# Reworked prologue: weight scales from row sums of magnitudes taken on the Scalar engine, and group-norm statistics in three image batches

A Trainium2 kernel in raw Bass, reviewed for correctness before it was run.

## The reference

~~~python
import numpy as np
import jax
import jax.numpy as jnp
def _softmax(x, axis=-1):
    return jax.nn.softmax(x, axis=axis)
def _gelu(x):
    return jax.nn.gelu(x, approximate=True)
def _silu(x):
    return jax.nn.silu(x)
def _sigmoid(x):
    return jax.nn.sigmoid(x)
def _layernorm(x, axis=-1, eps=1e-05):
    m = jnp.mean(x, axis=axis, keepdims=True)
    v = jnp.var(x, axis=axis, keepdims=True)
    return (x - m) / jnp.sqrt(v + eps)
def _scatter_add(tgt, idx, src, axis=0):
    return tgt.at[idx].add(src)
def _segment_sum(src, seg, n):
    return jax.ops.segment_sum(src, seg, n)
kernel_name = 'mk_conv_preact_d1_conv_nchw256_r2_446599'
def setup_inputs(seed: int=0):
    np.random.seed(seed)
    _w = jnp.asarray
    def _rec_inputs():
        import jax
        import jax.numpy as jnp
        _gk = jax.random.key(seed)
        x = 7.22e-05 + 1 * jax.random.normal(jax.random.fold_in(_gk, 1), (8, 128, 32, 32), jnp.float32)
        return x
    x = _rec_inputs()
    def _L0_conv_setup():
        import jax, jax.numpy as jnp
        import numpy as np
        from jax import lax
        B, C, H, W = (8, 128, 32, 32)
        def _conv1d(x, w, b):
            y = lax.conv_general_dilated(x, w, (1,), ((1, 1),), dimension_numbers=('NCH', 'OIH', 'NCH'))
            return y + b[None, :, None]
        def _gru_step(x, h, wih, whh):
            gi = x @ wih.T
            gh = h @ whh.T
            ir, iz, i_n = jnp.split(gi, 3, axis=-1)
            hr, hz, h_n = jnp.split(gh, 3, axis=-1)
            r = jax.nn.sigmoid(ir + hr)
            z = jax.nn.sigmoid(iz + hz)
            n = jnp.tanh(i_n + r * h_n)
            return (1.0 - z) * n + z * h
        def _direction(xs, wih, whh, cw, cb):
            T, b, c, L = xs.shape
            def step(h, xr):
                xi = xr.transpose(0, 2, 1).reshape(b * L, c)
                out = _gru_step(xi, h, wih, whh)
                ctx = out.reshape(b, L, c).transpose(0, 2, 1)
                h_new = jnp.tanh(_conv1d(ctx, cw, cb)).transpose(0, 2, 1).reshape(b * L, c)
                return (h_new, ctx)
            h0 = jnp.zeros((b * L, c), xs.dtype)
            _, ctxs = lax.scan(step, h0, xs)
            return ctxs
        key = jax.random.key(seed)
        ks = jax.random.split(key, 20)
        s = 1.0 / np.sqrt(C)
        d = {'x': jax.random.normal(ks[0], (B, C, H, W), jnp.float32)}
        names = ['d', 'u', 'l', 'r']
        for i, nm in enumerate(names):
            d[f'wih_{nm}'] = jax.random.normal(ks[1 + 4 * i], (3 * C, C), jnp.float32) * s
            d[f'whh_{nm}'] = jax.random.normal(ks[2 + 4 * i], (3 * C, C), jnp.float32) * s
            d[f'cw_{nm}'] = jax.random.normal(ks[3 + 4 * i], (C, C, 3), jnp.float32) * s
            d[f'cb_{nm}'] = jnp.zeros((C,), jnp.float32)
        d['w_comb'] = jax.random.normal(ks[17], (C, 4 * C), jnp.float32) * (1.0 / np.sqrt(4 * C))
        d['b_comb'] = jnp.zeros((C,), jnp.float32)
        return d
    _L0_conv_all = _L0_conv_setup()
    _L0_conv_in = {k: v for k, v in _L0_conv_all.items() if k in ('wih_d', 'whh_d', 'cw_d', 'cb_d', 'wih_u', 'whh_u', 'cw_u', 'cb_u', 'wih_l', 'whh_l', 'cw_l', 'cb_l', 'wih_r', 'whh_r', 'cw_r', 'cb_r', 'w_comb', 'b_comb')}
    del _L0_conv_all
    return {'x': x, 'L0_conv_wih_d': _L0_conv_in['wih_d'], 'L0_conv_whh_d': _L0_conv_in['whh_d'], 'L0_conv_cw_d': _L0_conv_in['cw_d'], 'L0_conv_cb_d': _L0_conv_in['cb_d'], 'L0_conv_wih_u': _L0_conv_in['wih_u'], 'L0_conv_whh_u': _L0_conv_in['whh_u'], 'L0_conv_cw_u': _L0_conv_in['cw_u'], 'L0_conv_cb_u': _L0_conv_in['cb_u'], 'L0_conv_wih_l': _L0_conv_in['wih_l'], 'L0_conv_whh_l': _L0_conv_in['whh_l'], 'L0_conv_cw_l': _L0_conv_in['cw_l'], 'L0_conv_cb_l': _L0_conv_in['cb_l'], 'L0_conv_wih_r': _L0_conv_in['wih_r'], 'L0_conv_whh_r': _L0_conv_in['whh_r'], 'L0_conv_cw_r': _L0_conv_in['cw_r'], 'L0_conv_cb_r': _L0_conv_in['cb_r'], 'L0_conv_w_comb': _L0_conv_in['w_comb'], 'L0_conv_b_comb': _L0_conv_in['b_comb']}
def reference(x, L0_conv_wih_d, L0_conv_whh_d, L0_conv_cw_d, L0_conv_cb_d, L0_conv_wih_u, L0_conv_whh_u, L0_conv_cw_u, L0_conv_cb_u, L0_conv_wih_l, L0_conv_whh_l, L0_conv_cw_l, L0_conv_cb_l, L0_conv_wih_r, L0_conv_whh_r, L0_conv_cw_r, L0_conv_cb_r, L0_conv_w_comb, L0_conv_b_comb):
    import jax
    import jax.numpy as jnp
    def _L0_conv_ref(x, wih_d, whh_d, cw_d, cb_d, wih_u, whh_u, cw_u, cb_u, wih_l, whh_l, cw_l, cb_l, wih_r, whh_r, cw_r, cb_r, w_comb, b_comb):
        import jax, jax.numpy as jnp
        import numpy as np
        from jax import lax
        B, C, H, W = (8, 128, 32, 32)
        def _conv1d(x, w, b):
            y = lax.conv_general_dilated(x, w, (1,), ((1, 1),), dimension_numbers=('NCH', 'OIH', 'NCH'))
            return y + b[None, :, None]
        def _gru_step(x, h, wih, whh):
            gi = x @ wih.T
            gh = h @ whh.T
            ir, iz, i_n = jnp.split(gi, 3, axis=-1)
            hr, hz, h_n = jnp.split(gh, 3, axis=-1)
            r = jax.nn.sigmoid(ir + hr)
            z = jax.nn.sigmoid(iz + hz)
            n = jnp.tanh(i_n + r * h_n)
            return (1.0 - z) * n + z * h
        def _direction(xs, wih, whh, cw, cb):
            T, b, c, L = xs.shape
            def step(h, xr):
                xi = xr.transpose(0, 2, 1).reshape(b * L, c)
                out = _gru_step(xi, h, wih, whh)
                ctx = out.reshape(b, L, c).transpose(0, 2, 1)
                h_new = jnp.tanh(_conv1d(ctx, cw, cb)).transpose(0, 2, 1).reshape(b * L, c)
                return (h_new, ctx)
            h0 = jnp.zeros((b * L, c), xs.dtype)
            _, ctxs = lax.scan(step, h0, xs)
            return ctxs
        b, c, h, w = x.shape
        xs_h = x.transpose(2, 0, 1, 3)
        ctx_above = _direction(xs_h, wih_d, whh_d, cw_d, cb_d).transpose(1, 2, 0, 3)
        ctx_below = _direction(xs_h[::-1], wih_u, whh_u, cw_u, cb_u)[::-1].transpose(1, 2, 0, 3)
        xs_w = x.transpose(3, 0, 1, 2)
        _unused_left = _direction(xs_w, wih_l, whh_l, cw_l, cb_l)
        ctx_left = _direction(xs_w[::-1], wih_r, whh_r, cw_r, cb_r)[::-1].transpose(1, 2, 3, 0)
        ctx_right = jnp.zeros_like(ctx_left)
        context_map = jnp.concatenate([ctx_above, ctx_below, ctx_left, ctx_right], axis=1)
        out = jnp.einsum('bchw,oc->bohw', context_map, w_comb) + b_comb[None, :, None, None]
        return out
    def _gn(v, G=32, eps=1e-05):
        B_, C_, H_, W_ = v.shape
        g = v.reshape(B_, G, C_ // G, H_, W_)
        m = jnp.mean(g, axis=(2, 3, 4), keepdims=True)
        s = jnp.var(g, axis=(2, 3, 4), keepdims=True)
        return ((g - m) / jnp.sqrt(s + eps)).reshape(v.shape)
    def _ln_c(v, eps=1e-06):
        m = jnp.mean(v, axis=1, keepdims=True)
        s = jnp.var(v, axis=1, keepdims=True)
        return (v - m) / jnp.sqrt(s + eps)
    def _ln_t(v, eps=1e-05):
        m = jnp.mean(v, axis=-1, keepdims=True)
        s = jnp.var(v, axis=-1, keepdims=True)
        return (v - m) / jnp.sqrt(s + eps)
    def _to_tokens(v):
        B_, C_, H_, W_ = v.shape
        return v.reshape(B_, C_, H_ * W_).transpose(0, 2, 1)
    def _from_tokens(t, like):
        B_, C_, H_, W_ = like.shape
        return t.transpose(0, 2, 1).reshape(B_, C_, H_, W_)
    x = x + _L0_conv_ref(_gn(x), L0_conv_wih_d, L0_conv_whh_d, L0_conv_cw_d, L0_conv_cb_d, L0_conv_wih_u, L0_conv_whh_u, L0_conv_cw_u, L0_conv_cb_u, L0_conv_wih_l, L0_conv_whh_l, L0_conv_cw_l, L0_conv_cb_l, L0_conv_wih_r, L0_conv_whh_r, L0_conv_cw_r, L0_conv_cb_r, L0_conv_w_comb, L0_conv_b_comb)
    return x
_drawn_inputs = setup_inputs
def setup_inputs(seed=0):
    import zlib
    import numpy as np
    out = dict(_drawn_inputs(seed))
    spreads = {'L0_conv_cb_d': (0.0, 0.1),
     'L0_conv_cb_u': (0.0, 0.272),
     'L0_conv_cb_l': (0.0, 0.1),
     'L0_conv_cb_r': (0.0, 0.1),
     'L0_conv_b_comb': (0.0, 0.1)}
    factors = {}
    for name, (base, spread) in spreads.items():
        noise = np.random.default_rng([zlib.crc32(name.encode()), seed]).standard_normal(out[name].shape)
        drawn = base * np.exp(spread * noise) if base else spread * noise
        out[name] = jnp.asarray(drawn.astype(out[name].dtype))
    for name, factor in factors.items():
        out[name] = (out[name] * factor).astype(out[name].dtype)
    return out
~~~

## The kernel before

This version passed the check below.

~~~python
import concourse.bass as bass
import concourse.mybir as mybir
B, C, H, W = 8, 128, 32, 32
GROUPS = 32
GROUP_C = C // GROUPS
LINE = W
STEPS = H
COLS = B * LINE
PAD = LINE + 2
SPACE = H * W
DIRS = 3
GATES = 3
TAPS = 3
DIR_BLOCKS = 2 * GATES + TAPS
BLOCKS = DIRS * DIR_BLOCKS + DIRS
SETS = 2 * DIRS + 1
EPS = 1e-5
ACT_SCALE = 512.0
W_TOP = 2.0 ** 14
LEAST_MAX = 2.0 ** -100
HI, LO = 0, 1
OUT_COLS = 512
CHUNK_ROWS = OUT_COLS // W
CHUNKS_B = SPACE // OUT_COLS
RING = 4
HALF_B = B // 2
def build(nc, x_d, w_d, bias_d, out_d):
    from contextlib import ExitStack
    f32, f16, i32 = mybir.dt.float32, mybir.dt.float16, mybir.dt.int32
    ALU, ACT, AX = mybir.AluOpType, mybir.ActivationFunctionType, mybir.AxisListType
    with ExitStack() as ctx:
        def sb(name, shape, dt):
            return ctx.enter_context(nc.sbuf_tensor(name, shape, dt))
        def sem(name):
            return ctx.enter_context(nc.semaphore(name))
        def per_dir(name):
            return [sem(f"{name}_{k}") for k in range(DIRS)]
        ctx_store = [sb(f"ctx_store_{k}", [C, 2, STEPS, B, PAD], f16) for k in range(DIRS)]
        x_rows = sb("x_rows", [C, 2, H, B, W], f16)
        x_col = sb("x_col", [C, 2, B, H], f16)
        x32 = sb("x32", [C, B, H, W], f32)
        w_parts = sb("w_parts", [C, 2, BLOCKS, C], f16)
        rz = [sb(f"rz_{k}", [C, 2, COLS], f32) for k in range(DIRS)]
        npre = [sb(f"npre_{k}", [C, COLS], f32) for k in range(DIRS)]
        nval = [sb(f"nval_{k}", [C, COLS], f32) for k in range(DIRS)]
        hval = [sb(f"hval_{k}", [C, COLS], f32) for k in range(DIRS)]
        context = [sb(f"context_{k}", [C, B, PAD], f32) for k in range(DIRS)]
        h_parts = [sb(f"h_parts_{k}", [C, 2, COLS], f16) for k in range(DIRS)]
        biases = sb("biases", [C, DIRS + 1], f32)
        absmax = sb("absmax", [C, SETS], f32)
        allmax = sb("allmax", [C, SETS], f32)
        pow2 = sb("pow2", [C, SETS], f32)
        w_scale = sb("w_scale", [C, SETS], f32)
        descale = sb("descale", [C, SETS], f32)
        group_avg = sb("group_avg", [C, C], f32)
        stats = sb("stats", [C, B, CHUNKS_B, 6], f32)
        meanvar = sb("meanvar", [C, B, 2], f32)
        gmean = sb("gmean", [C, B], f32)
        dev = sb("dev", [C, B], f32)
        gvar = sb("gvar", [C, B], f32)
        minus_half = sb("minus_half", [C, B], f32)
        inv_std = sb("inv_std", [C, B], f32)
        x_scale = sb("x_scale", [C, B], f32)
        x_norm = ctx_store[0][:].rearrange("p a t b l -> p (a t b l)")[:, 0:2 * B * SPACE] \
            .bitcast(f32).rearrange("p (b h w) -> p b h w", b=B, h=H)
        w32 = ctx_store[1][:].rearrange("p a t b l -> p (a t b l)")[:, 0:2 * BLOCKS * C] \
            .bitcast(f32).rearrange("p (n c) -> p n c", n=BLOCKS)
        y_sb = x_rows[:].rearrange("p a h b w -> p (a h b w)").bitcast(f32) \
            .rearrange("p (n s) -> p n s", n=B * CHUNKS_B)
        def bank(name):
            return ctx.enter_context(nc.psum_tensor(name, [C, 512], f32))
        rz_bank = [bank(f"rz_bank_{k}") for k in range(DIRS)]
        n_bank = [bank(f"n_bank_{k}") for k in range(DIRS)]
        conv_bank = [bank(f"conv_bank_{i}") for i in range(2)]
        y_bank = [rz_bank[0], n_bank[0], rz_bank[1], n_bank[1]]
        w_loaded = per_dir("w_loaded")
        bias_loaded = sem("bias_loaded")
        x_loaded = [sem(f"x_loaded_{b}") for b in range(B)]
        pool_built = sem("pool_built")
        sides_zero = sem("sides_zero")
        stats_done = sem("stats_done")
        aggr_done = sem("aggr_done")
        mean_avg = sem("mean_avg")
        dve_chain = sem("dve_chain")
        spread_done = sem("spread_done")
        var_avg = sem("var_avg")
        var_eps = sem("var_eps")
        pow_done = sem("pow_done")
        x_normed = sem("x_normed")
        x_hi_done = sem("x_hi_done")
        x_lo_pool = sem("x_lo_pool")
        x_lo_dve = sem("x_lo_dve")
        x_col_done = sem("x_col_done")
        max_done = sem("max_done")
        allmax_done = sem("allmax_done")
        scale_done = sem("scale_done")
        w_scaled = sem("w_scaled")
        w_hi_done = sem("w_hi_done")
        w_lo_done = sem("w_lo_done")
        rz_ready = per_dir("rz_ready")
        n_ready = per_dir("n_ready")
        conv_ready = per_dir("conv_ready")
        sig_done = per_dir("sig_done")
        rh_done = per_dir("rh_done")
        npre_done = per_dir("npre_done")
        n_done = per_dir("n_done")
        zn_done = per_dir("zn_done")
        ctx_done = per_dir("ctx_done")
        ctx_hi_done = per_dir("ctx_hi_done")
        ctx_lo_done = per_dir("ctx_lo_done")
        h_done = per_dir("h_done")
        h_hi_done = per_dir("h_hi_done")
        h_lo_done = per_dir("h_lo_done")
        y_ready = sem("y_ready")
        y_biased = sem("y_biased")
        y_summed = sem("y_summed")
        y_stored = sem("y_stored")
        def line(k, step):
            return step if k == 0 else step * -1 + (STEPS - 1)
        def lagged(t, j, lag):
            return (j - lag) % DIRS, t + (j - lag) // DIRS
        def exists(step, last=STEPS - 1):
            return not isinstance(step, int) or 0 <= step <= last
        def is_first(step):
            return isinstance(step, int) and step == 0
        def blocks(eng, block):
            for t in (0, 1):
                for j in range(DIRS):
                    block(t, j)
            with eng.Fori(2, STEPS - 1) as t:
                for j in range(DIRS):
                    block(t, j)
            for t in (STEPS - 1, STEPS):
                for j in range(DIRS):
                    block(t, j)
        def ahead(eng, *operands):
            for x in operands:
                if isinstance(x, int):
                    continue
                if isinstance(x, bass.AP):
                    eng.lower_ap(x)
                else:
                    eng.compute_val(x)
        def context_lines(k, s, part):
            return ctx_store[k][:, part, line(k, s), :, :].rearrange("p b l -> p (b l)")
        def w_block(part, k, n):
            return w_parts[:, part, k * DIR_BLOCKS + n, :]
        def gate_scale(k):
            return descale[:, k:k + 1]
        def conv_scale(k):
            return descale[:, DIRS + k:DIRS + k + 1]
        block = ctx.enter_context(nc.Block())
        @block.sync
        def _(sp):
            for b in range(B):
                if b < DIRS:
                    lo, hi = b * DIR_BLOCKS, (b + 1) * DIR_BLOCKS if b < DIRS - 1 else BLOCKS
                    sp.dma_start(w32[:, lo:hi, :], w_d[:, lo * C:hi * C].rearrange("p (n c) -> p n c", c=C)) \
                        .then_inc(w_loaded[b], 16)
                sp.dma_start(x32[:, b, :, :], x_d[b, :, :, :]).then_inc(x_loaded[b], 16)
            sp.dma_start(biases[:], bias_d).then_inc(bias_loaded, 16)
            for c in range(B * CHUNKS_B):
                b, part = divmod(c, CHUNKS_B)
                sp.wait_ge(y_summed, c + 1)
                sp.dma_start(out_d[b, :, part * CHUNK_ROWS:(part + 1) * CHUNK_ROWS, :]
                             .rearrange("c h w -> c (h w)"), y_sb[:, c, :]) \
                    .then_inc(y_stored, 16)
            sp.wait_ge(y_stored, 16 * B * CHUNKS_B)
        @block.gpsimd
        def _(pool):
            nc.gpsimd.memset(minus_half[:], -0.5)
            nc.gpsimd.memset(group_avg[:], 1.0 / GROUP_C).then_inc(pool_built, 1)
            groups = group_avg[:].rearrange("p (g c) -> p g c", g=GROUPS)
            pool.wait_ge(pool_built, 1)
            nc.gpsimd.affine_select(out=groups, in_=groups, compare_op=ALU.is_ge, fill=0.0, base=0,
                                    pattern=[[-GROUP_C, GROUPS], [0, GROUP_C]],
                                    channel_multiplier=1).then_inc(pool_built, 1)
            pool.wait_ge(pool_built, 2)
            nc.gpsimd.affine_select(out=groups, in_=groups, compare_op=ALU.is_ge, fill=0.0,
                                    base=GROUP_C - 1, pattern=[[GROUP_C, GROUPS], [0, GROUP_C]],
                                    channel_multiplier=-1).then_inc(pool_built, 1)
            for k in range(DIRS):
                nc.gpsimd.memset(context[k][:, :, 0:PAD:PAD - 1], 0.0).then_inc(sides_zero, 1)
            pool.wait_ge(max_done, SETS)
            nc.gpsimd.partition_all_reduce(allmax[:], absmax[:], C, bass.bass_isa.ReduceOp.max) \
                .then_inc(allmax_done, 1)
            for s, (_, lo, hi) in enumerate(WEIGHT_SETS):
                if s in POW_BEFORE:
                    half = POW_BEFORE.index(s)
                    pool.wait_ge(var_eps, half + 1)
                    hb = slice(half * HALF_B, (half + 1) * HALF_B)
                    nc.gpsimd.tensor_tensor(out=inv_std[:, hb], in0=gvar[:, hb], in1=minus_half[:, hb],
                                            op=ALU.pow).then_inc(pow_done, 1)
                pool.wait_ge(w_hi_done, s + 1)
                nc.gpsimd.tensor_tensor(out=w_parts[:, LO, lo:hi, :], in0=w32[:, lo:hi, :],
                                        in1=w_parts[:, HI, lo:hi, :], op=ALU.subtract) \
                    .then_inc(w_lo_done, 1)
            for b in range(POOL_IMAGES):
                pool.wait_ge(x_hi_done, b + 1)
                nc.gpsimd.tensor_tensor(out=x_rows[:, LO, :, b, :], in0=x_norm[:, b, :, :],
                                        in1=x_rows[:, HI, :, b, :], op=ALU.subtract).then_inc(x_lo_pool, 1)
        @block.scalar
        def _(act):
            act.wait_ge(scale_done, 1)
            def scale_weights(s):
                n, lo, hi = WEIGHT_SETS[s]
                nc.scalar.activation(w32[:, lo:hi, :], w32[:, lo:hi, :], ACT.Copy,
                                     scale=w_scale[:, n:n + 1]).then_inc(w_scaled, 1)
            scale_weights(0)
            for s, (_, lo, hi) in enumerate(WEIGHT_SETS):
                if s + 1 < SETS:
                    scale_weights(s + 1)
                act.wait_ge(w_scaled, s + 1)
                nc.scalar.activation(w_parts[:, HI, lo:hi, :], w32[:, lo:hi, :], ACT.Copy) \
                    .then_inc(w_hi_done, 1)
            for b in range(B):
                act.wait_ge(x_normed, b + 1)
                nc.scalar.activation(x_rows[:, HI, :, b, :], x_norm[:, b, :, :], ACT.Copy) \
                    .then_inc(x_hi_done, 1)
            act.wait_ge(bias_loaded, 16)
            act.wait_ge(x_lo_pool, POOL_IMAGES)
            act.wait_ge(x_lo_dve, B - POOL_IMAGES)
            act.wait_ge(sides_zero, DIRS)
            def column(s):
                nc.scalar.activation(x_col[:], x_rows[:, :, :, :, line(2, s)].rearrange("p a h b -> p a b h"),
                                     ACT.Copy).then_inc(x_col_done, 1)
            def gates(k, s):
                act.wait_ge(rz_ready[k], s + 1)
                nc.scalar.activation(rz[k][:].rearrange("p g c -> p (g c)"), rz_bank[k][:],
                                     ACT.Sigmoid, scale=gate_scale(k)).then_inc(sig_done[k], 1)
            def steps(t, j):
                k, s = lagged(t, j, 0)
                if exists(s):
                    ahead(act, s + 1, line(k, s) * (B * PAD))
                    act.wait_ge(npre_done[k], s + 1)
                    nc.scalar.activation(nval[k][:], npre[k][:], ACT.Tanh).then_inc(n_done[k], 1)
                k, s = lagged(t, j, 1)
                if exists(s, STEPS - 2):
                    act.wait_ge(conv_ready[k], s + 1)
                    nc.scalar.activation(hval[k][:], conv_bank[k % 2][:, 0:COLS], ACT.Tanh,
                                         bias=biases[:, k:k + 1], scale=conv_scale(k)) \
                        .then_inc(h_done[k], 1)
                k, s = lagged(t, j, -1)
                if exists(s):
                    gates(k, s)
                k, s = lagged(t, j, 0)
                if exists(s):
                    act.wait_ge(ctx_done[k], s + 1)
                    nc.scalar.activation(context_lines(k, s, HI),
                                         context[k][:].rearrange("p b l -> p (b l)"),
                                         ACT.Copy, scale=ACT_SCALE).then_inc(ctx_hi_done[k], 1)
                k, s = lagged(t, j, 1)
                if exists(s, STEPS - 2):
                    act.wait_ge(h_done[k], s + 1)
                    nc.scalar.activation(h_parts[k][:, HI, :], hval[k][:], ACT.Copy, scale=ACT_SCALE) \
                        .then_inc(h_hi_done[k], 1)
                if j == DIRS - 1 and exists(t + 1):
                    column(t + 1)
            column(0)
            gates(0, 0)
            blocks(act, steps)
            for c in range(B * CHUNKS_B):
                act.wait_ge(y_ready, c + 1)
                nc.scalar.activation(y_sb[:, c, :], y_bank[c % RING][:], ACT.Identity,
                                     bias=biases[:, DIRS:DIRS + 1],
                                     scale=descale[:, 2 * DIRS:2 * DIRS + 1]).then_inc(y_biased, 1)
        @block.vector
        def _(dve):
            chained = [0]
            def chain(instruction):
                chained[0] += 1
                instruction.then_inc(dve_chain, 1)
                dve.wait_ge(dve_chain, chained[0])
            def weight_max(k):
                dve.wait_ge(w_loaded[k], 16)
                for n, lo, hi in WEIGHT_SETS[2 * k:2 * k + 2 if k < DIRS - 1 else SETS]:
                    nc.vector.tensor_reduce(out=absmax[:, n:n + 1],
                                            in_=w32[:, lo:hi, :].rearrange("p n c -> p (n c)"), axis=AX.X,
                                            op=ALU.max, apply_absolute_value=True).then_inc(max_done, 1)
            def image_stats(b):
                dve.wait_ge(x_loaded[b], 16)
                for i in range(CHUNKS_B):
                    rows = slice(i * CHUNK_ROWS, (i + 1) * CHUNK_ROWS)
                    nc.vector.bn_stats(out=stats[:, b, i, :],
                                       in_=x32[:, b, rows, :].rearrange("p h w -> p (h w)")) \
                        .then_inc(stats_done, 1)
                dve.wait_ge(stats_done, CHUNKS_B * (b + 1))
                nc.vector.bn_aggr(out=meanvar[:, b, :], in_=stats[:, b, :, :].rearrange("p i s -> p (i s)")) \
                    .then_inc(aggr_done, 1)
            def combine(half):
                hb = slice(half * HALF_B, (half + 1) * HALF_B)
                dve.wait_ge(mean_avg, half + 1)
                chain(nc.vector.tensor_copy(gmean[:, hb], conv_bank[0][:, hb]))
                chain(nc.vector.tensor_tensor(out=dev[:, hb], in0=meanvar[:, hb, 0], in1=gmean[:, hb],
                                              op=ALU.subtract))
                chain(nc.vector.tensor_tensor(out=dev[:, hb], in0=dev[:, hb], in1=dev[:, hb], op=ALU.mult))
                nc.vector.tensor_tensor(out=dev[:, hb], in0=dev[:, hb], in1=meanvar[:, hb, 1],
                                        op=ALU.add).then_inc(spread_done, 1)
                dve.wait_ge(var_avg, half + 1)
                nc.vector.tensor_scalar(gvar[:, hb], conv_bank[0][:, B + half * HALF_B:B + (half + 1) * HALF_B],
                                        EPS, None, ALU.add).then_inc(var_eps, 1)
            def scales(half):
                hb = slice(half * HALF_B, (half + 1) * HALF_B)
                dve.wait_ge(pow_done, half + 1)
                chain(nc.vector.tensor_scalar(x_scale[:, hb], inv_std[:, hb], ACT_SCALE, None, ALU.mult))
            def normalise(b):
                nc.vector.tensor_scalar(x_norm[:, b, :, :].rearrange("p h w -> p (h w)"),
                                        x32[:, b, :, :].rearrange("p h w -> p (h w)"),
                                        gmean[:, b:b + 1], x_scale[:, b:b + 1],
                                        ALU.subtract, ALU.mult).then_inc(x_normed, 1)
            def x_lo(b):
                dve.wait_ge(x_hi_done, b + 1)
                nc.vector.tensor_tensor(out=x_rows[:, LO, :, b, :], in0=x_norm[:, b, :, :],
                                        in1=x_rows[:, HI, :, b, :], op=ALU.subtract).then_inc(x_lo_dve, 1)
            for b in range(DIRS):
                weight_max(b)
                image_stats(b)
            dve.wait_ge(allmax_done, 1)
            chain(nc.vector.tensor_scalar(allmax[:], allmax[:], LEAST_MAX, None, ALU.max))
            chain(nc.vector.tensor_scalar(pow2[:].bitcast(i32), allmax[:].bitcast(i32), 0x7F800000, None,
                                          ALU.bitwise_and))
            chain(nc.vector.tensor_scalar(descale[:], pow2[:], 1.0 / (W_TOP * ACT_SCALE), None, ALU.mult))
            chain(nc.vector.reciprocal(w_scale[:], pow2[:]))
            chained[0] += 1
            nc.vector.tensor_scalar(w_scale[:], w_scale[:], W_TOP, None, ALU.mult).then_inc(scale_done, 1)
            chained[0] -= 1
            for b in range(DIRS, HALF_B):
                image_stats(b)
            combine(0)
            image_stats(HALF_B)
            scales(0)
            for b in range(HALF_B + 1, B):
                normalise(b - HALF_B - 1)
                image_stats(b)
            combine(1)
            normalise(HALF_B - 1)
            scales(1)
            for b in range(HALF_B, B):
                normalise(b)
            for b in range(POOL_IMAGES, B):
                x_lo(b)
            def lines(ap):
                return ap.rearrange("p (b l) -> p b l", b=B)
            def blend(k, s):
                zh, z = rz[k][:, 0, :], rz[k][:, 1, :]
                dve.wait_ge(n_done[k], s + 1)
                if is_first(s):
                    dve.wait_ge(sig_done[k], 1)
                nc.vector.scalar_tensor_tensor(nval[k][:], z, 1.0, nval[k][:], ALU.subtract,
                                               ALU.mult).then_inc(zn_done[k], 1)
                dve.wait_ge(zn_done[k], s + 1)
                if is_first(s):
                    nc.vector.tensor_scalar(context[k][:, :, 1:1 + LINE], lines(nval[k][:]), -1.0, None,
                                            ALU.mult).then_inc(ctx_done[k], 1)
                else:
                    nc.vector.tensor_tensor(out=context[k][:, :, 1:1 + LINE], in0=lines(zh),
                                            in1=lines(nval[k][:]), op=ALU.subtract).then_inc(ctx_done[k], 1)
            def reset_hidden(k, s):
                dve.wait_ge(sig_done[k], s + 1)
                dve.wait_ge(n_ready[k], s + 1)
                nc.vector.scalar_tensor_tensor(npre[k][:], n_bank[k][:, COLS:2 * COLS], gate_scale(k),
                                               rz[k][:, 0, :], ALU.mult, ALU.mult).then_inc(rh_done[k], 1)
            def context_lo(k, s):
                dve.wait_ge(ctx_hi_done[k], s + 1)
                nc.vector.scalar_tensor_tensor(
                    context_lines(k, s, LO), context[k][:].rearrange("p b l -> p (b l)"), ACT_SCALE,
                    context_lines(k, s, HI), ALU.mult, ALU.subtract).then_inc(ctx_lo_done[k], 1)
            def tanh_argument(k, s):
                if is_first(s):
                    dve.wait_ge(n_ready[k], 1)
                    nc.vector.tensor_scalar(npre[k][:], n_bank[k][:, 0:COLS], gate_scale(k), None,
                                            ALU.mult).then_inc(npre_done[k], 1)
                else:
                    dve.wait_ge(rh_done[k], s)
                    nc.vector.scalar_tensor_tensor(npre[k][:], n_bank[k][:, 0:COLS], gate_scale(k),
                                                   npre[k][:], ALU.mult, ALU.add).then_inc(npre_done[k], 1)
            def hidden_lo(k, s):
                dve.wait_ge(h_hi_done[k], s + 1)
                nc.vector.scalar_tensor_tensor(h_parts[k][:, LO, :], hval[k][:], ACT_SCALE,
                                               h_parts[k][:, HI, :], ALU.mult,
                                               ALU.subtract).then_inc(h_lo_done[k], 1)
            def z_times_h(k):
                nc.vector.tensor_tensor(out=rz[k][:, 0, :], in0=rz[k][:, 1, :], in1=hval[k][:], op=ALU.mult)
            def steps(t, j):
                now, nxt, before = lagged(t, j, 0), lagged(t, j, -1), lagged(t, j, 1)
                if exists(now[1]):
                    ahead(dve, now[1] + 1, context_lines(*now, HI), context_lines(*now, LO))
                    blend(*now)
                if exists(nxt[1]) and not is_first(nxt[1]):
                    reset_hidden(*nxt)
                if exists(now[1]):
                    context_lo(*now)
                if exists(nxt[1]):
                    tanh_argument(*nxt)
                if exists(before[1], STEPS - 2):
                    hidden_lo(*before)
                if exists(nxt[1]) and not is_first(nxt[1]):
                    z_times_h(nxt[0])
            dve.wait_ge(sides_zero, DIRS)
            tanh_argument(0, 0)
            blocks(dve, steps)
            for c in range(B * CHUNKS_B):
                b, part = divmod(c, CHUNKS_B)
                dve.wait_ge(y_biased, c + 1)
                nc.vector.tensor_tensor(out=y_sb[:, c, :], in0=y_sb[:, c, :],
                                        in1=x32[:, b, part * CHUNK_ROWS:(part + 1) * CHUNK_ROWS, :]
                                        .rearrange("p h w -> p (h w)"),
                                        op=ALU.add).then_inc(y_summed, 1)
        @block.tensor
        def _(pe):
            pe.wait_ge(pool_built, 3)
            for half in range(2):
                hb = slice(half * HALF_B, (half + 1) * HALF_B)
                pe.wait_ge(aggr_done, (half + 1) * HALF_B)
                nc.tensor.matmul(conv_bank[0][:, hb], group_avg[:], meanvar[:, hb, 0], start=True,
                                 stop=True).then_inc(mean_avg, 1)
                pe.wait_ge(spread_done, half + 1)
                nc.tensor.matmul(conv_bank[0][:, B + half * HALF_B:B + (half + 1) * HALF_B], group_avg[:],
                                 dev[:, hb], start=True, stop=True).then_inc(var_avg, 1)
            def passes(out, k, n, parts, hi_or_lo, start=False, stop=False):
                last = nc.tensor.matmul(out, w_block(HI, k, n), parts(hi_or_lo), start=start,
                                        stop=stop and hi_or_lo == LO, skip_group_check=True)
                if hi_or_lo == HI:
                    last = nc.tensor.matmul(out, w_block(LO, k, n), parts(HI), start=False, stop=False,
                                            skip_group_check=True)
                return last
            def input_products(k, s):
                first = is_first(s)
                def x_parts(part):
                    store = x_col if k == 2 else x_rows[:, :, line(k, s), :, :]
                    return store[:, part, :, :].rearrange("p b l -> p (b l)")
                ahead(pe, s, x_parts(HI), x_parts(LO))
                if k == 2:
                    pe.wait_ge(x_col_done, s + 1)
                if not first:
                    pe.wait_ge(sig_done[k], s)
                for gate in range(2):
                    out = rz_bank[k][:, gate * COLS:(gate + 1) * COLS]
                    passes(out, k, gate, x_parts, HI, start=gate == 0)
                    last = passes(out, k, gate, x_parts, LO, stop=first and gate == 1)
                if first:
                    last.then_inc(rz_ready[k], 1)
                else:
                    pe.wait_ge(npre_done[k], s)
                passes(n_bank[k][:, 0:COLS], k, 2, x_parts, HI, start=True)
                last = passes(n_bank[k][:, 0:COLS], k, 2, x_parts, LO, stop=first)
                if first:
                    last.then_inc(n_ready[k], 1)
            def hidden_products(k, s):
                def parts(part):
                    return h_parts[k][:, part, :]
                pe.wait_ge(h_hi_done[k], s)
                for gate in range(2):
                    passes(rz_bank[k][:, gate * COLS:(gate + 1) * COLS], k, GATES + gate, parts, HI)
                pe.wait_ge(h_lo_done[k], s)
                for gate in range(2):
                    last = passes(rz_bank[k][:, gate * COLS:(gate + 1) * COLS], k, GATES + gate, parts, LO,
                                  stop=gate == 1)
                last.then_inc(rz_ready[k], 1)
                passes(n_bank[k][:, COLS:2 * COLS], k, GATES + 2, parts, HI)
                passes(n_bank[k][:, COLS:2 * COLS], k, GATES + 2, parts, LO, stop=True) \
                    .then_inc(n_ready[k], 1)
            def convolution(k, s):
                out = conv_bank[k % 2][:, 0:COLS].rearrange("p (b l) -> p b l", b=B)
                def tap_lines(part, tap):
                    return ctx_store[k][:, part, line(k, s), :, tap:tap + LINE]
                ahead(pe, s + 1, *(tap_lines(part, tap) for part in (HI, LO) for tap in range(TAPS)))
                pe.wait_ge(ctx_hi_done[k], s + 1)
                if k == 2:
                    pe.wait_ge(h_done[0], s + 1)
                elif not is_first(s):
                    pe.wait_ge(h_done[1 if k == 1 else 2], s)
                for part in (HI, LO):
                    if part == LO:
                        pe.wait_ge(ctx_lo_done[k], s + 1)
                    for tap in range(TAPS):
                        last = passes(out, k, 2 * GATES + tap,
                                      lambda p: tap_lines(p, tap), part, start=part == HI and tap == 0, stop=tap == TAPS - 1)
                last.then_inc(conv_ready[k], 1)
            def steps(t, j):
                k, s = lagged(t, j, 2)
                if exists(s, STEPS - 2):
                    convolution(k, s)
                k, s = lagged(t, j, 0)
                if exists(s) and not is_first(s):
                    hidden_products(k, s)
                k, s = lagged(t, j, -1)
                if exists(s):
                    input_products(k, s)
            pe.wait_ge(w_lo_done, SETS)
            pe.wait_ge(x_lo_pool, POOL_IMAGES)
            pe.wait_ge(x_lo_dve, B - POOL_IMAGES)
            pe.wait_ge(var_eps, 2)
            input_products(0, 0)
            blocks(pe, steps)
            def chunk_part(c, k, start, stop):
                b, part = divmod(c, CHUNKS_B)
                rows = slice(part * CHUNK_ROWS, (part + 1) * CHUNK_ROWS)
                out = y_bank[c % RING][:].rearrange("p (h w) -> p h w", h=CHUNK_ROWS)
                def ctx_part(p):
                    if k == 2:
                        cells = slice(1 + part * CHUNK_ROWS, 1 + (part + 1) * CHUNK_ROWS)
                        return ctx_store[2][:, p, :, b, cells].rearrange("p w h -> p h w")
                    return ctx_store[k][:, p, rows, b, 1:1 + LINE]
                wk = DIRS * DIR_BLOCKS + k
                nc.tensor.matmul(out, w_parts[:, HI, wk, :], ctx_part(HI), start=start, stop=False,
                                 skip_group_check=True)
                nc.tensor.matmul(out, w_parts[:, LO, wk, :], ctx_part(HI), start=False, stop=False,
                                 skip_group_check=True)
                return nc.tensor.matmul(out, w_parts[:, HI, wk, :], ctx_part(LO), start=False, stop=stop,
                                        skip_group_check=True)
            for k in range(DIRS - 1):
                pe.wait_ge(ctx_lo_done[k], STEPS)
            for c0 in range(0, B * CHUNKS_B, RING):
                for c in range(c0, c0 + RING):
                    if c >= RING:
                        pe.wait_ge(y_biased, c - RING + 1)
                    chunk_part(c, 0, True, False)
                    chunk_part(c, 1, False, False)
                if c0 == 0:
                    pe.wait_ge(ctx_lo_done[2], STEPS)
                for c in range(c0, c0 + RING):
                    chunk_part(c, 2, False, True).then_inc(y_ready, 1)
def _weight_sets():
    sets = []
    for k in range(DIRS):
        conv = k * DIR_BLOCKS + 2 * GATES
        sets += [(k, k * DIR_BLOCKS, conv), (DIRS + k, conv, (k + 1) * DIR_BLOCKS)]
    return sets + [(2 * DIRS, DIRS * DIR_BLOCKS, BLOCKS)]
WEIGHT_SETS = _weight_sets()
POW_BEFORE = (0, 4)
POOL_IMAGES = 3
def kernel(**inputs):
    import numpy as np
    import concourse.bacc as bacc
    from concourse.bass_utils import run_bass_kernel_spmd
    blocks = []
    for d in ("d", "u", "r"):
        blocks.append(np.asarray(inputs[f"L0_conv_wih_{d}"]).T)
        blocks.append(np.asarray(inputs[f"L0_conv_whh_{d}"]).T)
        blocks.append(np.asarray(inputs[f"L0_conv_cw_{d}"]).transpose(1, 2, 0).reshape(C, TAPS * C))
    blocks.append(np.asarray(inputs["L0_conv_w_comb"]).T.reshape(DIRS + 1, C, C)[:DIRS]
                  .transpose(1, 0, 2).reshape(C, DIRS * C))
    arrays = {
        "x": np.ascontiguousarray(inputs["x"]),
        "weights": np.ascontiguousarray(np.concatenate(blocks, axis=1)),
        "biases": np.ascontiguousarray(np.stack(
            [np.asarray(inputs[n]) for n in ("L0_conv_cb_d", "L0_conv_cb_u", "L0_conv_cb_r", "L0_conv_b_comb")],
            axis=1)),
    }
    nc = bacc.Bacc("TRN2", target_bir_lowering=False, num_devices=1)
    aps = [nc.dram_tensor(f"{n}_dram", a.shape, mybir.dt.from_np(a.dtype), kind="ExternalInput").ap()
           for n, a in arrays.items()]
    out = nc.dram_tensor("out_dram", (B, C, H, W), mybir.dt.float32, kind="ExternalOutput").ap()
    build(nc, *aps, out)
    return run_bass_kernel_spmd(nc, [{f"{n}_dram": a for n, a in arrays.items()}], core_ids=[0]).results[0]["out_dram"]
~~~

## The change

The prologue is rearranged so that the Vector engine no longer scans the weights. The Scalar engine takes each weight set's sum of magnitudes with an `ACT.Abs` activation and `accum_out`, and the power-of-two scale comes from the largest row sum instead of the largest element. Group-norm statistics are combined in batches of 4, 3 and 1 images, with normalisation interleaved so that waits on the Tensor and GpSimd engines are hidden. An early one-column sigmoid brings the activation table in ahead of time, and image loads go before weight loads.

~~~diff
--- before.py
+++ after.py
@@ -16,15 +16,15 @@
 SETS = 2 * DIRS + 1
 EPS = 1e-5
 ACT_SCALE = 512.0
 W_TOP = 2.0 ** 14
-LEAST_MAX = 2.0 ** -100
+LEAST_SUM = 2.0 ** -100
 HI, LO = 0, 1
 OUT_COLS = 512
 CHUNK_ROWS = OUT_COLS // W
 CHUNKS_B = SPACE // OUT_COLS
 RING = 4
-HALF_B = B // 2
+BATCHES = ((0, 4), (4, 7), (7, 8))
 def build(nc, x_d, w_d, bias_d, out_d):
     from contextlib import ExitStack
     f32, f16, i32 = mybir.dt.float32, mybir.dt.float16, mybir.dt.int32
     ALU, ACT, AX = mybir.AluOpType, mybir.ActivationFunctionType, mybir.AxisListType
@@ -46,13 +46,14 @@
         hval = [sb(f"hval_{k}", [C, COLS], f32) for k in range(DIRS)]
         context = [sb(f"context_{k}", [C, B, PAD], f32) for k in range(DIRS)]
         h_parts = [sb(f"h_parts_{k}", [C, 2, COLS], f16) for k in range(DIRS)]
         biases = sb("biases", [C, DIRS + 1], f32)
-        absmax = sb("absmax", [C, SETS], f32)
-        allmax = sb("allmax", [C, SETS], f32)
+        abs_sum = sb("abs_sum", [C, SETS], f32)
+        allsum = sb("allsum", [C, SETS], f32)
         pow2 = sb("pow2", [C, SETS], f32)
         w_scale = sb("w_scale", [C, SETS], f32)
         descale = sb("descale", [C, SETS], f32)
+        first_sigmoid = sb("first_sigmoid", [C, 1], f32)
         group_avg = sb("group_avg", [C, C], f32)
         stats = sb("stats", [C, B, CHUNKS_B, 6], f32)
         meanvar = sb("meanvar", [C, B, 2], f32)
         gmean = sb("gmean", [C, B], f32)
@@ -63,8 +64,10 @@
         x_scale = sb("x_scale", [C, B], f32)
         x_norm = ctx_store[0][:].rearrange("p a t b l -> p (a t b l)")[:, 0:2 * B * SPACE] \
             .bitcast(f32).rearrange("p (b h w) -> p b h w", b=B, h=H)
         w32 = ctx_store[1][:].rearrange("p a t b l -> p (a t b l)")[:, 0:2 * BLOCKS * C] \
+            .bitcast(f32).rearrange("p (n c) -> p n c", n=BLOCKS)
+        magnitudes = ctx_store[2][:].rearrange("p a t b l -> p (a t b l)")[:, 0:2 * BLOCKS * C] \
             .bitcast(f32).rearrange("p (n c) -> p n c", n=BLOCKS)
         y_sb = x_rows[:].rearrange("p a h b w -> p (a h b w)").bitcast(f32) \
             .rearrange("p (n s) -> p n s", n=B * CHUNKS_B)
         def bank(name):
@@ -90,10 +93,10 @@
         x_hi_done = sem("x_hi_done")
         x_lo_pool = sem("x_lo_pool")
         x_lo_dve = sem("x_lo_dve")
         x_col_done = sem("x_col_done")
-        max_done = sem("max_done")
-        allmax_done = sem("allmax_done")
+        sum_done = sem("sum_done")
+        allsum_done = sem("allsum_done")
         scale_done = sem("scale_done")
         w_scaled = sem("w_scaled")
         w_hi_done = sem("w_hi_done")
         w_lo_done = sem("w_lo_done")
@@ -152,13 +155,13 @@
         block = ctx.enter_context(nc.Block())
         @block.sync
         def _(sp):
             for b in range(B):
+                sp.dma_start(x32[:, b, :, :], x_d[b, :, :, :]).then_inc(x_loaded[b], 16)
                 if b < DIRS:
                     lo, hi = b * DIR_BLOCKS, (b + 1) * DIR_BLOCKS if b < DIRS - 1 else BLOCKS
                     sp.dma_start(w32[:, lo:hi, :], w_d[:, lo * C:hi * C].rearrange("p (n c) -> p n c", c=C)) \
                         .then_inc(w_loaded[b], 16)
-                sp.dma_start(x32[:, b, :, :], x_d[b, :, :, :]).then_inc(x_loaded[b], 16)
             sp.dma_start(biases[:], bias_d).then_inc(bias_loaded, 16)
             for c in range(B * CHUNKS_B):
                 b, part = divmod(c, CHUNKS_B)
                 sp.wait_ge(y_summed, c + 1)
@@ -180,18 +183,19 @@
                                     base=GROUP_C - 1, pattern=[[GROUP_C, GROUPS], [0, GROUP_C]],
                                     channel_multiplier=-1).then_inc(pool_built, 1)
             for k in range(DIRS):
                 nc.gpsimd.memset(context[k][:, :, 0:PAD:PAD - 1], 0.0).then_inc(sides_zero, 1)
-            pool.wait_ge(max_done, SETS)
-            nc.gpsimd.partition_all_reduce(allmax[:], absmax[:], C, bass.bass_isa.ReduceOp.max) \
-                .then_inc(allmax_done, 1)
+            pool.wait_ge(sum_done, SETS)
+            nc.gpsimd.partition_all_reduce(allsum[:], abs_sum[:], C, bass.bass_isa.ReduceOp.max) \
+                .then_inc(allsum_done, 1)
+            def inverse_deviation(n):
+                first, end = BATCHES[n]
+                pool.wait_ge(var_eps, n + 1)
+                nc.gpsimd.tensor_tensor(out=inv_std[:, first:end], in0=gvar[:, first:end],
+                                        in1=minus_half[:, first:end], op=ALU.pow).then_inc(pow_done, 1)
             for s, (_, lo, hi) in enumerate(WEIGHT_SETS):
                 if s in POW_BEFORE:
-                    half = POW_BEFORE.index(s)
-                    pool.wait_ge(var_eps, half + 1)
-                    hb = slice(half * HALF_B, (half + 1) * HALF_B)
-                    nc.gpsimd.tensor_tensor(out=inv_std[:, hb], in0=gvar[:, hb], in1=minus_half[:, hb],
-                                            op=ALU.pow).then_inc(pow_done, 1)
+                    inverse_deviation(POW_BEFORE.index(s))
                 pool.wait_ge(w_hi_done, s + 1)
                 nc.gpsimd.tensor_tensor(out=w_parts[:, LO, lo:hi, :], in0=w32[:, lo:hi, :],
                                         in1=w_parts[:, HI, lo:hi, :], op=ALU.subtract) \
                     .then_inc(w_lo_done, 1)
@@ -200,8 +204,15 @@
                 nc.gpsimd.tensor_tensor(out=x_rows[:, LO, :, b, :], in0=x_norm[:, b, :, :],
                                         in1=x_rows[:, HI, :, b, :], op=ALU.subtract).then_inc(x_lo_pool, 1)
         @block.scalar
         def _(act):
+            act.wait_ge(pool_built, 1)
+            nc.scalar.activation(first_sigmoid[:], minus_half[:, 0:1], ACT.Sigmoid)
+            for k in range(DIRS):
+                act.wait_ge(w_loaded[k], 16)
+                for n, lo, hi in WEIGHT_SETS[2 * k:2 * k + 2 if k < DIRS - 1 else SETS]:
+                    nc.scalar.activation(magnitudes[:, lo:hi, :], w32[:, lo:hi, :], ACT.Abs,
+                                         accum_out=abs_sum[:, n:n + 1]).then_inc(sum_done, 1)
             act.wait_ge(scale_done, 1)
             def scale_weights(s):
                 n, lo, hi = WEIGHT_SETS[s]
                 nc.scalar.activation(w32[:, lo:hi, :], w32[:, lo:hi, :], ACT.Copy,
@@ -270,14 +281,8 @@
             def chain(instruction):
                 chained[0] += 1
                 instruction.then_inc(dve_chain, 1)
                 dve.wait_ge(dve_chain, chained[0])
-            def weight_max(k):
-                dve.wait_ge(w_loaded[k], 16)
-                for n, lo, hi in WEIGHT_SETS[2 * k:2 * k + 2 if k < DIRS - 1 else SETS]:
-                    nc.vector.tensor_reduce(out=absmax[:, n:n + 1],
-                                            in_=w32[:, lo:hi, :].rearrange("p n c -> p (n c)"), axis=AX.X,
-                                            op=ALU.max, apply_absolute_value=True).then_inc(max_done, 1)
             def image_stats(b):
                 dve.wait_ge(x_loaded[b], 16)
                 for i in range(CHUNKS_B):
                     rows = slice(i * CHUNK_ROWS, (i + 1) * CHUNK_ROWS)
@@ -286,24 +291,26 @@
                         .then_inc(stats_done, 1)
                 dve.wait_ge(stats_done, CHUNKS_B * (b + 1))
                 nc.vector.bn_aggr(out=meanvar[:, b, :], in_=stats[:, b, :, :].rearrange("p i s -> p (i s)")) \
                     .then_inc(aggr_done, 1)
-            def combine(half):
-                hb = slice(half * HALF_B, (half + 1) * HALF_B)
-                dve.wait_ge(mean_avg, half + 1)
-                chain(nc.vector.tensor_copy(gmean[:, hb], conv_bank[0][:, hb]))
-                chain(nc.vector.tensor_tensor(out=dev[:, hb], in0=meanvar[:, hb, 0], in1=gmean[:, hb],
+            def spread(n):
+                ims = slice(*BATCHES[n])
+                dve.wait_ge(mean_avg, n + 1)
+                chain(nc.vector.tensor_copy(gmean[:, ims], conv_bank[0][:, ims]))
+                chain(nc.vector.tensor_tensor(out=dev[:, ims], in0=meanvar[:, ims, 0], in1=gmean[:, ims],
                                               op=ALU.subtract))
-                chain(nc.vector.tensor_tensor(out=dev[:, hb], in0=dev[:, hb], in1=dev[:, hb], op=ALU.mult))
-                nc.vector.tensor_tensor(out=dev[:, hb], in0=dev[:, hb], in1=meanvar[:, hb, 1],
+                chain(nc.vector.tensor_tensor(out=dev[:, ims], in0=dev[:, ims], in1=dev[:, ims], op=ALU.mult))
+                nc.vector.tensor_tensor(out=dev[:, ims], in0=dev[:, ims], in1=meanvar[:, ims, 1],
                                         op=ALU.add).then_inc(spread_done, 1)
-                dve.wait_ge(var_avg, half + 1)
-                nc.vector.tensor_scalar(gvar[:, hb], conv_bank[0][:, B + half * HALF_B:B + (half + 1) * HALF_B],
-                                        EPS, None, ALU.add).then_inc(var_eps, 1)
-            def scales(half):
-                hb = slice(half * HALF_B, (half + 1) * HALF_B)
-                dve.wait_ge(pow_done, half + 1)
-                chain(nc.vector.tensor_scalar(x_scale[:, hb], inv_std[:, hb], ACT_SCALE, None, ALU.mult))
+            def variance(n):
+                first, end = BATCHES[n]
+                dve.wait_ge(var_avg, n + 1)
+                nc.vector.tensor_scalar(gvar[:, first:end], conv_bank[0][:, B + first:B + end], EPS, None,
+                                        ALU.add).then_inc(var_eps, 1)
+            def factor(n):
+                ims = slice(*BATCHES[n])
+                dve.wait_ge(pow_done, n + 1)
+                chain(nc.vector.tensor_scalar(x_scale[:, ims], inv_std[:, ims], ACT_SCALE, None, ALU.mult))
             def normalise(b):
                 nc.vector.tensor_scalar(x_norm[:, b, :, :].rearrange("p h w -> p (h w)"),
                                         x32[:, b, :, :].rearrange("p h w -> p (h w)"),
                                         gmean[:, b:b + 1], x_scale[:, b:b + 1],
@@ -311,33 +318,40 @@
             def x_lo(b):
                 dve.wait_ge(x_hi_done, b + 1)
                 nc.vector.tensor_tensor(out=x_rows[:, LO, :, b, :], in0=x_norm[:, b, :, :],
                                         in1=x_rows[:, HI, :, b, :], op=ALU.subtract).then_inc(x_lo_dve, 1)
-            for b in range(DIRS):
-                weight_max(b)
+            def weight_scales():
+                dve.wait_ge(allsum_done, 1)
+                chain(nc.vector.tensor_scalar(allsum[:], allsum[:], LEAST_SUM, None, ALU.max))
+                chain(nc.vector.tensor_scalar(pow2[:].bitcast(i32), allsum[:].bitcast(i32), 0x7F800000, None,
+                                              ALU.bitwise_and))
+                chain(nc.vector.tensor_scalar(descale[:], pow2[:], 1.0 / (W_TOP * ACT_SCALE), None, ALU.mult))
+                chain(nc.vector.reciprocal(w_scale[:], pow2[:]))
+                nc.vector.tensor_scalar(w_scale[:], w_scale[:], W_TOP, None, ALU.mult).then_inc(scale_done, 1)
+            for b in range(4):
                 image_stats(b)
-            dve.wait_ge(allmax_done, 1)
-            chain(nc.vector.tensor_scalar(allmax[:], allmax[:], LEAST_MAX, None, ALU.max))
-            chain(nc.vector.tensor_scalar(pow2[:].bitcast(i32), allmax[:].bitcast(i32), 0x7F800000, None,
-                                          ALU.bitwise_and))
-            chain(nc.vector.tensor_scalar(descale[:], pow2[:], 1.0 / (W_TOP * ACT_SCALE), None, ALU.mult))
-            chain(nc.vector.reciprocal(w_scale[:], pow2[:]))
-            chained[0] += 1
-            nc.vector.tensor_scalar(w_scale[:], w_scale[:], W_TOP, None, ALU.mult).then_inc(scale_done, 1)
-            chained[0] -= 1
-            for b in range(DIRS, HALF_B):
-                image_stats(b)
-            combine(0)
-            image_stats(HALF_B)
-            scales(0)
-            for b in range(HALF_B + 1, B):
-                normalise(b - HALF_B - 1)
-                image_stats(b)
-            combine(1)
-            normalise(HALF_B - 1)
-            scales(1)
-            for b in range(HALF_B, B):
-                normalise(b)
+            weight_scales()
+            spread(0)
+            image_stats(4)
+            variance(0)
+            image_stats(5)
+            factor(0)
+            normalise(0)
+            image_stats(6)
+            normalise(1)
+            spread(1)
+            normalise(2)
+            variance(1)
+            image_stats(7)
+            normalise(3)
+            spread(2)
+            factor(1)
+            normalise(4)
+            variance(2)
+            normalise(5)
+            normalise(6)
+            factor(2)
+            normalise(7)
             for b in range(POOL_IMAGES, B):
                 x_lo(b)
             def lines(ap):
                 return ap.rearrange("p (b l) -> p b l", b=B)
@@ -408,16 +422,15 @@
                                         op=ALU.add).then_inc(y_summed, 1)
         @block.tensor
         def _(pe):
             pe.wait_ge(pool_built, 3)
-            for half in range(2):
-                hb = slice(half * HALF_B, (half + 1) * HALF_B)
-                pe.wait_ge(aggr_done, (half + 1) * HALF_B)
-                nc.tensor.matmul(conv_bank[0][:, hb], group_avg[:], meanvar[:, hb, 0], start=True,
-                                 stop=True).then_inc(mean_avg, 1)
-                pe.wait_ge(spread_done, half + 1)
-                nc.tensor.matmul(conv_bank[0][:, B + half * HALF_B:B + (half + 1) * HALF_B], group_avg[:],
-                                 dev[:, hb], start=True, stop=True).then_inc(var_avg, 1)
+            for n, (first, end) in enumerate(BATCHES):
+                pe.wait_ge(aggr_done, end)
+                nc.tensor.matmul(conv_bank[0][:, first:end], group_avg[:], meanvar[:, first:end, 0],
+                                 start=True, stop=True).then_inc(mean_avg, 1)
+                pe.wait_ge(spread_done, n + 1)
+                nc.tensor.matmul(conv_bank[0][:, B + first:B + end], group_avg[:], dev[:, first:end],
+                                 start=True, stop=True).then_inc(var_avg, 1)
             def passes(out, k, n, parts, hi_or_lo, start=False, stop=False):
                 last = nc.tensor.matmul(out, w_block(HI, k, n), parts(hi_or_lo), start=start,
                                         stop=stop and hi_or_lo == LO, skip_group_check=True)
                 if hi_or_lo == HI:
@@ -489,9 +502,9 @@
                     input_products(k, s)
             pe.wait_ge(w_lo_done, SETS)
             pe.wait_ge(x_lo_pool, POOL_IMAGES)
             pe.wait_ge(x_lo_dve, B - POOL_IMAGES)
-            pe.wait_ge(var_eps, 2)
+            pe.wait_ge(var_eps, len(BATCHES))
             input_products(0, 0)
             blocks(pe, steps)
             def chunk_part(c, k, start, stop):
                 b, part = divmod(c, CHUNKS_B)
@@ -527,9 +540,9 @@
         conv = k * DIR_BLOCKS + 2 * GATES
         sets += [(k, k * DIR_BLOCKS, conv), (DIRS + k, conv, (k + 1) * DIR_BLOCKS)]
     return sets + [(2 * DIRS, DIRS * DIR_BLOCKS, BLOCKS)]
 WEIGHT_SETS = _weight_sets()
-POW_BEFORE = (0, 4)
+POW_BEFORE = (0, 1, 3)
 POOL_IMAGES = 3
 def kernel(**inputs):
     import numpy as np
     import concourse.bacc as bacc
~~~

## The check

The check is the build for the chip, then a run in the instruction-level simulator with its race detector on. The run must end, and the outputs must be finite and agree with the reference within bounds. The ways it can end:

A. it passes
B. a data race: two accesses to the same memory (SBUF, PSUM or DRAM) that nothing orders, a PSUM bank conflict among them
C. a semaphore race: a wait that different increments can meet, or an increment or clear that is not ordered with a wait and can change what the wait sees
D. deadlock or hang: instructions wait on each other for ever, whether the build finds the cycle, the simulator stops, or the run times out
E. NaN or inf turns up in an output or on the way
F. wrong values: finite, but they differ from the reference by more than the check allows
G. a read of memory that was never written or still holds another tile's data, or an access out of bounds
H. the build refuses the kernel: no space, an operand or instruction that the hardware rules do not allow, or a check of the builder such as low-precision accumulation
I. the chip stops the program with an error

## The review, before the run

**conv_bank[0], shared by Tensor writes and Vector reads (highest risk).**
- The skill's page on PSUM says that two engines in one bank and quadrant collide even at different columns, so every write needs an order against earlier reads.
- Batch 0: the mean matmul waits `aggr_done` 4. `spread(0)` copies columns 0:4 before it signals `spread_done` 1, and the variance matmul waits for that. `variance(0)` reads 8:12 after `var_avg` 1.
- Batch 1: its mean matmul waits `pe.wait_ge(aggr_done, end)` with end = 7. The seventh increment is in `image_stats(6)`, which Vector issues after `variance(0)`.
- Batch 2 waits for 8, in `image_stats(7)`, issued after `variance(1)`.
- `pe.wait_ge(var_eps, len(BATCHES))` covers `variance(2)` before the main products. No write meets an open read.

**Deadlock.** Vector order against producers:
- `weight_scales` needs `allsum_done`, which needs seven `sum_done`. Scalar gives 2 + 2 + 3 = 7 and needs only `pool_built` and the loads.
- `factor(0)` needs `pow_done` 1, which Pool issues at s = 0 after `var_eps` 1.
- `factor(1)` needs Pool at s = 1: `w_hi_done` 1 and `var_eps` 2. `variance(1)` comes earlier on Vector.
- `factor(2)` needs Pool at s = 3: `w_hi_done` 3 and `var_eps` 3. `variance(2)` comes earlier.
- Scalar finishes all seven weight sets without waiting on images, so nothing closes a cycle. `POW_BEFORE` has three entries for three batches.

**magnitudes in ctx_store[2].**
- It takes 2·30·128 = 7680 f16 slots of 17408. The HI half is 8704, so only HI is touched.
- Scalar writes it and nobody reads it. Later `context_lines(2, s, HI)` writes by Scalar come after `act.wait_ge(scale_done, 1)`, which follows every `sum_done` through Pool and Vector.
- Every padded column of each HI line is rewritten before the convolution reads it.

**w32.** Scalar waits `w_loaded[k]` itself. Its magnitude reads are ordered before the in-place `scale_weights` by the same `scale_done` chain.

**minus_half.** Its memset has no increment. Scalar reads it after `act.wait_ge(pool_built, 1)`, raised by the following Pool memset. This relies on in-order completion on Pool. The passing version relied on the same thing: Pool's `pow` read `minus_half` with only later Pool increments between. Similarly, `z_times_h` carries no increment, and its write to `rz` is ordered against Scalar's next sigmoid only through later Vector increments. This place and `accum_out` deserve the least trust.

**accum_out.** Each call writes its own `abs_sum` column, f32, [128,1]. If the accumulator carried over between calls, the sum would only grow. The scale would still be valid, because `descale` and `w_scale` come from the same `pow2`.

**Numerics.**
- |w| ≤ row sum < 2·pow2, so scaled weights stay under 2^15 and f16 cannot overflow.
- Gate sets: 768 elements of mean magnitude about 0.07 give a sum near 54–60, so pow2 = 32 and the scale is 512. Typical weights become about 45, the HI spacing there is 2^-5, and LO is at most 2^-6.
- The pair still holds about 22 bits. Even flushing LO below 2^-14 would cost about 1e-6 relative.
- Convolution and combine sets get scales near 1024 and 2048, equally safe.

**Other checks, found safe.**
- `dve_chain`: 4 + 9 + 3 increments, each waited in order. The removed `+= 1` and `-= 1` pair had no effect.
- `normalise(b)` always follows its batch's `spread` and `factor`. The order is 0..7, so `x_normed` counts match Scalar's `b + 1`.
- `gmean`, `dev`, `gvar`, `inv_std` and `x_scale` are used in disjoint column slices. Widths 3 and 1 are legal for the matmul and elementwise operations.
- `first_sigmoid` is never read.
- SBUF is about 209.4 kB per partition against roughly 213 kB usable. One four-byte column is added.
- The semaphore count is unchanged.

Chances: A 89%, B 4%, C 1%, D 1%, E 1%, F 1%, G 1%, H 2%, I 0%.

Forecast: A

## The result

The version passed the check.

## An earlier try

An earlier version of this change failed with a data race:

~~~text
RaceCondition: Single-core race (core 0)
WRITE(ctx_store_2) without proper synchronization with prior op WRITE(ctx_store_2) which is Activation instruction #2, but this WRITE is only synchronized with Activation instructions through #0.
Prior Instruction I-141 : ACT Activation wait:S[w_loaded_0]>=16 out=[dt.float32@ctx_store_2_set:[[8704, 128], [1, 768]], dt.float32@abs_sum_set:[[7, 128], [1, 1]]] in=[dt.float32@ctx_store_1_set:[[8704, 128], [1, 768]], 0, 1, 0] func=ActivationFunctionType.Abs  update:S[sum_done]++1
Current Instruction I-142 : ACT Activation out=[dt.float32@ctx_store_2_set:[[8704, 128], [1, 384]], dt.float32@abs_sum_set+3:[[7, 128], [1, 1]]] in=[dt.float32@ctx_store_1_set+768:[[8704, 128], [1, 384]], 0, 1, 0] func=ActivationFunctionType.Abs  update:S[sum_done]++1
~~~

From that version to this one:

~~~diff
--- before.py
+++ after.py
@@ -66,7 +66,8 @@
             .bitcast(f32).rearrange("p (b h w) -> p b h w", b=B, h=H)
         w32 = ctx_store[1][:].rearrange("p a t b l -> p (a t b l)")[:, 0:2 * BLOCKS * C] \
             .bitcast(f32).rearrange("p (n c) -> p n c", n=BLOCKS)
-        magnitudes = ctx_store[2][:].rearrange("p a t b l -> p (a t b l)")[:, 0:4 * GATES * C].bitcast(f32)
+        magnitudes = ctx_store[2][:].rearrange("p a t b l -> p (a t b l)")[:, 0:2 * BLOCKS * C] \
+            .bitcast(f32).rearrange("p (n c) -> p n c", n=BLOCKS)
         y_sb = x_rows[:].rearrange("p a h b w -> p (a h b w)").bitcast(f32) \
             .rearrange("p (n s) -> p n s", n=B * CHUNKS_B)
         def bank(name):
@@ -209,8 +210,7 @@
             for k in range(DIRS):
                 act.wait_ge(w_loaded[k], 16)
                 for n, lo, hi in WEIGHT_SETS[2 * k:2 * k + 2 if k < DIRS - 1 else SETS]:
-                    nc.scalar.activation(magnitudes[:, 0:(hi - lo) * C],
-                                         w32[:, lo:hi, :].rearrange("p n c -> p (n c)"), ACT.Abs,
+                    nc.scalar.activation(magnitudes[:, lo:hi, :], w32[:, lo:hi, :], ACT.Abs,
                                          accum_out=abs_sum[:, n:n + 1]).then_inc(sum_done, 1)
             act.wait_ge(scale_done, 1)
             def scale_weights(s):
~~~

## Why

**The Abs output in `ctx_store[2]`.** Nothing reads `magnitudes`, but all seven Abs activations write it, and two activations' unsynchronised writes to the same bytes are a race to the detector even though both run on the Scalar engine. The earlier try shows this: every set wrote from offset 0. I-141 wrote `[1, 768]` and I-142 wrote `[1, 384]` over the same bytes with no wait between them. The detector stopped there, although both instructions run on the Scalar engine.

This version writes `magnitudes[:, lo:hi, :]`. The sets in `WEIGHT_SETS` partition the 30 blocks, so the seven ranges are disjoint, and `abs_sum[:, n:n + 1]` gives each its own column. The diff between the two versions changes only this destination, its size and the matching shape of the input view, so the pair of runs decides the point.

The whole range is 2·30·128 = 7680 f16 slots and fits in the HI half of 8704. The later context writes to that half are also from Scalar. They follow `act.wait_ge(scale_done, 1)`, which follows all seven `sum_done` through Pool's `pool.wait_ge(sum_done, SETS)` and Vector's wait on `allsum_done`. The same chain puts the Abs reads of `w32` before the in-place scaling.

**`conv_bank[0]`.** Tensor writes six small products into one bank that Vector reads.
- Inside a batch, `mean_avg`, `spread_done` and `var_avg` alternate the two engines.
- Between batches, the order comes from where Vector's calls stand. The second mean product waits `aggr_done` 7, raised by `image_stats(6)`, which is issued after `variance(0)`. The third waits 8, raised by `image_stats(7)`, issued after `variance(1)`.
- `pe.wait_ge(var_eps, len(BATCHES))` puts the last read before the main products.

If `variance(1)` stood after `image_stats(7)`, the third mean product would have nothing ordering it after that read: a bank conflict (not run).

**Semaphore totals.**
- `sum_done` gets 2 + 2 + 3 = 7 increments against `SETS` = 7.
- `pow_done` must reach 3. `POW_BEFORE = (0, 1, 3)` gives three `pow` calls, and on Vector `variance(0)`, `variance(1)` and `variance(2)` each precede the `factor` of the same batch.
- Pool also waits on `w_hi_done`, but Scalar produces all seven of those after `scale_done` without waiting on an image, so no cycle closes.

With the old `(0, 4)`, only two `pow` calls would be made. Vector would then wait for ever in `factor(2)` (not run).

**`minus_half`.** Its memset has no increment. Scalar reads it after `pool_built` 1, raised by the next Pool memset. The race message speaks of being synchronised with Activation instructions "through #0", which suggests that the detector counts an engine's earlier instructions as covered. The pass agrees with that.

**The scale.** Every |w| is at most its row sum, and `pow2` is the power of two at or below the largest row sum, so |w| < 2·`pow2`. After scaling by 2^14/`pow2`, weights stay below 2^15, inside f16. `descale` uses the same `pow2`, so a larger scale base cancels as a factor. For gate sets `pow2` is about 32 and typical weights land near 45, where HI and LO together still keep about 22 bits.

**What is not settled.** The runs do not show the error margin. They do not show whether `accum_out` starts from zero in each call, because a larger sum would also give a valid scale here. They give no timing, so whether the early sigmoid or the batching saves anything is open.

## On a chip

The simulator pass leaves open whether the unincremented `minus_half` memset has landed on every Pool core when Scalar reads it behind the next memset's increment. The Trainium skill's GPSIMD page says that consecutive Pool instructions are no barrier between cores and that an instruction completes when all eight have finished, but it does not name this case. No chip run is shown.

## The review in hindsight

The forecast was right, and the steps that carried it were the bank ordering by call position (`aggr_done` 7 after `variance(0)`, 8 after `variance(1)`) and the count of three `pow` calls for three batches.

There is one real gap. On `magnitudes` the review wrote "Scalar writes it and nobody reads it" and went on to the later context writes. It never asked whether the seven Abs activations overwrite one another. That was the hazard that stopped the earlier try, and having no reader does not remove it. The line that closes it is `nc.scalar.activation(magnitudes[:, lo:hi, :], w32[:, lo:hi, :], ACT.Abs,`, since the `lo:hi` ranges of `WEIGHT_SETS` do not overlap. The verdict held because the code was right, not because this suspicion had been closed.

It named `minus_half` and `accum_out` as least trusted. `minus_half` was matched to a similar reliance in the passing version, where the reader was Pool itself and not Scalar. `accum_out` was shown to be harmless if its sum carried over between calls; other faults of it were not considered. The pass contradicts neither treatment.

## What to carry to other kernels

When an instruction is run only for its accumulator, check its discarded main output too: repeated writes to one scratch range with no wait or explicit drain between them are a race to the detector, even on one engine and with no reader. Give each its own range, or put a wait or an explicit drain between them. When a shared PSUM bank is split into more batches, find for each new write the increment it waits on, and confirm that this increment cannot fire before every earlier read of the bank, by any engine, has completed.
